# A change to a kernel

A Trainium2 kernel in raw Bass for eight cores. Each change is traced through the code before it is run; then its result is given, and at the end why.

## The inputs

From the reference program:

~~~python
kernel_name = 'mk_hybrid_d2_jaxref_r8_0025a0'
~~~

The reference program's inputs, by name, type and shape, before any split over the cores:

~~~text
L0_attn_a_x: float32 [4, 512, 128]
L0_attn_a_Wq: float32 [128, 128]
L0_attn_a_bq: float32 [128]
L0_attn_a_Wk: float32 [128, 128]
L0_attn_a_bk: float32 [128]
L0_attn_a_Wv: float32 [128, 128]
L0_attn_a_bv: float32 [128]
L0_attn_a_Wo: float32 [128, 128]
L0_attn_a_bo: float32 [128]
L0_attn_b_w_cq: float32 [128, 96]
L0_attn_b_g_qnorm: float32 [96]
L0_attn_b_w_dq_nope: float32 [96, 512]
L0_attn_b_w_dq_rope: float32 [96, 1024]
L0_attn_b_w_ckv: float32 [128, 32]
L0_attn_b_g_kvnorm: float32 [32]
L0_attn_b_w_dk_nope: float32 [32, 512]
L0_attn_b_w_dv: float32 [32, 512]
L0_attn_b_w_krope: float32 [128, 64]
L0_attn_b_w_imp: float32 [128, 1]
L0_attn_b_w_selk: float32 [128, 1536]
L0_attn_b_w_selv: float32 [128, 512]
L0_attn_b_w_wink: float32 [128, 1536]
L0_attn_b_w_winv: float32 [128, 512]
L0_attn_b_w_gate: float32 [128, 3]
L0_attn_b_w_proj: float32 [512, 128]
L0_ffn_n1_w: float32 [128]
L0_ffn_n2_w: float32 [128]
L0_ffn_wq: float32 [128, 128]
L0_ffn_wk: float32 [128, 128]
L0_ffn_wv: float32 [128, 128]
L0_ffn_wo: float32 [128, 128]
L0_ffn_qn_w: float32 [8]
L0_ffn_kn_w: float32 [8]
L0_ffn_gate_w: float32 [4, 128]
L0_ffn_e0_up: float32 [256, 128]
L0_ffn_e0_down: float32 [128, 256]
L0_ffn_e1_w1: float32 [256, 128]
L0_ffn_e1_w2: float32 [256, 128]
L0_ffn_e1_down: float32 [128, 256]
L0_ffn_e2_l1: float32 [256, 128]
L0_ffn_e2_l2: float32 [256, 256]
L0_ffn_e2_l3: float32 [256, 256]
L0_ffn_e2_l4: float32 [128, 256]
L0_ffn_e3_down: float32 [128, 128]
L0_ffn_e3_up: float32 [256, 128]
L0_ffn_e3_out: float32 [128, 256]
L1_attn_a_Wq: float32 [128, 128]
L1_attn_a_bq: float32 [128]
L1_attn_a_Wk: float32 [128, 128]
L1_attn_a_bk: float32 [128]
L1_attn_a_Wv: float32 [128, 128]
L1_attn_a_bv: float32 [128]
L1_attn_a_Wbeta: float32 [128, 128]
L1_attn_a_bbeta: float32 [128]
L1_attn_a_Walpha: float32 [128, 128]
L1_attn_a_balpha: float32 [128]
L1_attn_b_w_qkv: float32 [128, 3072]
L1_attn_b_w_gates: float32 [128, 16]
L1_attn_b_w_out: float32 [1024, 128]
L1_ffn_weight: float32 [128, 128]
L1_ffn_bias: float32 [128]
~~~

## The kernel

This version passes the check below. Parts that the changes do not touch are left out, as marked.

~~~python
from contextlib import ExitStack
import numpy as np
from concourse import mybir
F32 = mybir.dt.float32
BF16 = mybir.dt.bfloat16
ALU = mybir.AluOpType
ACT = mybir.ActivationFunctionType
AX = mybir.AxisListType
P = 128
BATCH, SEQ, D = 4, 512, 128
CORES = 8
NT = SEQ // P
NG = 4
# ... lines 14 to 82 left out
def linear_attention(nc, m, x, weights, tables):
# ... lines 84 to 87 left out
    with ExitStack() as ctx:
        s, used = sems(nc, ctx, "lin", LN_SEMS + "consts swapped x_in tables_in rest_in wqkv_in rows_in ones q_clear k_clear v_clear "
                       "proj low exps high phi vcopy turned laid "
                       "scores masked state_sum state numden numden_out den_turned den_eps rden rden_wide spread normed "
                       "out_sum residual")
        with nc.Block() as block:
# ... lines 94 to 109 left out
            def _(pe):
# ... lines 111 to 126 left out
                def turn(g):
                    for k, pad in enumerate((m.Kp, m.Qp)):
# ... lines 129 to 135 left out
                        mm.then_inc(s["turned"], 1)
# ... lines 137 to 181 left out
                        turn(g + 2)
                    if g + 2 == NG:
                        pe.wait_ge(s["laid"], 2 * NG)
                        for t in range(NT):
                            pe.matmul(m.ps[7][:, t * P:(t + 1) * P], m.ones[0:1, 0:P],
                                      m.w["a_brow"][:, 384:512], start=(t == 0), stop=False,
                                      skip_group_check=True)
                    values(g)
                pe.wait_ge(m.other_weights, 16)
                project(pe, m, s, m.ps[7], m.w["a_wo"], started=True)
            @block.scalar
            def _(act):
                act.wait_ge(s["ones"], 1)
                warm(act, m, ACT.Sqrt)
                ln_scalar(act, m, s)
                warm(act, m, ACT.Exp)
                ln_copy(act, m, s, 0)
                act.wait_ge(s["v_clear"], 4)
                for t in range(NT):
                    act.wait_ge(s["low"], t + 1)
                    act.activation(m.B1[:, t, :], m.B1[:, t, :], ACT.Exp).then_inc(s["exps"], 1)
                    act.wait_ge(s["high"], t + 1)
                    act.copy(m.Vp[:, t, :, 0:8], heads8(m.ps[1 + t][:, 256:384])).then_inc(s["vcopy"], 1)
                def lay(g):
                    act.wait_ge(s["turned"], 2 * g + 1)
                    act.copy(keys_of(g), m.ps[6][:]).then_inc(s["laid"], 1)
                    act.wait_ge(s["turned"], 2 * g + 2)
                    act.copy(m.QTall[:, g, :], m.ps[7][:]).then_inc(s["laid"], 1)
                lay(0)
                lay(1)
                for g in range(NG):
                    if g + 2 < NG:
                        lay(g + 2)
                    take_numden(act, m, s, g, turned_first=g == NG - 1)
            @block.vector
            def _(dve):
                dve.memset(m.ones[:], 1.0).then_inc(s["ones"], 1)
                dve.memset(m.Qp[:], 0.0).then_inc(s["q_clear"], 1)
                dve.wait_ge(s["x_in"], 16)
                ln_vector(dve, m, s)
                dve.wait_ge(s["q_clear"], 1)
                dve.wait_ge(s["k_clear"], 1)
                dve.wait_ge(s["tables_in"], 16)
                def phi(t):
                    dve.wait_ge(s["exps"], t + 1)
                    dve.wait_ge(s["high"], t + 1)
                    for k, pad in enumerate((m.Qp, m.Kp)):
                        r = slice(P * k, P * k + P)
                        dve.tensor_tensor(pad[:, t, :, 0:8], heads8(m.B1[:, t, r]),
                                          heads8(m.B2[:, t, r]), ALU.add).then_inc(s["phi"], 1)
                for t in range(NT):
                    dve.wait_ge(s["proj"], t + 1)
                    dve.tensor_scalar(m.B1[:, t, :], m.ps[1 + t][:, 0:256], 0.0, None,
                                      ALU.min).then_inc(s["low"], 1)
                    dve.tensor_scalar(m.B2[:, t, :], m.ps[1 + t][:, 0:256], 0.0, None,
                                      ALU.max).then_inc(s["high"], 1)
                    if t:
                        phi(t - 1)
                phi(NT - 1)
                def masks(g):
                    if g >= 2:
                        dve.wait_ge(s["numden"], g - 1)
                    dve.wait_ge(s["state_sum"], g + 1)
                    dve.tensor_tensor(m.S[:, g % 2, :, :],
                                      m.ps[4][:, 0:3 * P].rearrange("p (c n) -> p c n", c=3),
                                      m.t["block"].unsqueeze(1).to_broadcast([P, 3, P]), ALU.mult
                                      ).then_inc(s["state"], 1)
                    dve.wait_ge(s["scores"], g + 1)
                    for j in range(4):
                        dve.tensor_tensor(weights_of(g, j).rearrange("p (c i) -> p c i", c=NT),
                                          m.ps[j][:].rearrange("p (c i) -> p c i", c=NT),
                                          m.t["upto"].unsqueeze(1).to_broadcast([P, NT, P]),
                                          ALU.mult).then_inc(s["masked"], 1)
                masks(0)
                masks(1)
                for g in range(NG):
                    invert(dve, m, s, g, 1e-6, from_bank=g == NG - 1)
                    if g + 2 < NG:
                        masks(g + 2)
                    if g + 1 == NG:
# ... lines 262 to 267 stand in the diff
            @block.gpsimd
            def _(pool):
                pool.memset(m.Kp[:], 0.0).then_inc(s["k_clear"], 1)
                pool.memset(m.Vp[:, :, :, 0:8], 0.0).then_inc(s["v_clear"], 1)
                pool.memset(m.Vp[:, :, :, 8:9], 1.0).then_inc(s["v_clear"], 1)
                pool.memset(m.Vp[:, :, :, 9:32], 0.0).then_inc(s["v_clear"], 1)
                pool.memset(m.NM[:], 0.0).then_inc(s["v_clear"], 1)
                pool.wait_ge(s["tables_in"], 16)
                pool.tensor_copy(m.identb[:], m.t["ident"]).then_inc(s["consts"], 1)
                pool.tensor_copy(m.mask_qk[:], m.t["mask_qk"]).then_inc(s["consts"], 1)
                pool.tensor_copy(m.mask_kq[:], m.t["mask_kq"])
                for g in range(NG - 1):
                    widen(pool, m, s, g)
                    scale_nums(pool, m, s, g)
        retire(m, ctx, used)
def flat(x):
    return x[:].rearrange("p t d -> p (t d)")
def heads8(x):
    return x.rearrange("p (h d) -> p h d", d=8)
def tile4(padded, t, g):
    return padded[:, t, 4 * g:4 * g + 4, :].rearrange("p h d -> p (h d)")
def take_numden(act, m, s, g, turned_first=False):
    if turned_first:
# ... lines 291 to 303 stand in the diff
        dens = small
    dve.reciprocal(small, dens).then_inc(s["rden"], 1)
def widen(engine, m, s, g):
    engine.wait_ge(s["rden"], g + 1)
    engine.tensor_copy(m.A[:].rearrange("p (n r) -> p n r", r=32), m.g16b[:].unsqueeze(2).to_broadcast([P, 16, 32])
# ... lines 309 to 318 stand in the diff
    act.activation(m.scratch[:, place:place + 1], m.ones[:, 0:1], func)
def keep_warm(pe, m, bank, times):
    for _ in range(times):
        pe.matmul(bank[:, 0:P], m.ident, m.X[:, 0, :], start=True, stop=True)
def project(pe, m, s, bank, weights, started=False):
    for g in range(NG):
        pe.wait_ge(s["normed"], g + 1)
        for t in range(NT):
            mm = pe.matmul(bank[:, t * P:(t + 1) * P], m.Aall[:, g, t * P:(t + 1) * P],
                           weights[:, g * P:(g + 1) * P], start=(g == 0 and t == 0 and not started),
                           stop=(g == NG - 1), skip_group_check=True)
    mm.then_inc(s["out_sum"], 1)
WIDTH = [SEQ - t * P for t in range(NT)]
UNITS = [[(0, 0)], [(1, 0), (3, 384)], [(2, 0)]]
UNIT_AT = [0, 512, 1024]
KEYS_AT = [0, 512, 1024, 512 + 384]
HEAD_COLS = 1280
def unit_cols(u):
    return sum(WIDTH[kt] for kt, _ in UNITS[u])
RMS_SEMS = "sq_sum sq_mean sq_std sq_rstd h_ready h_turned h_laid "
FFN_EPS = 1.1920929e-07
def rms_scalar_sum(act, m, s, after=None):
    for t in range(NT):
        if after:
            act.wait_ge(s[after], t + 1)
        act.activation(m.B1[:, t, 0:P], m.Y[:, t, :], ACT.Square, accum_out=m.sq[:, t:t + 1]
                       ).then_inc(s["sq_sum"], 1)
def rms_scalar_root(act, m, s):
    act.wait_ge(s["sq_mean"], 1)
    act.activation(m.std[:], m.var[:], ACT.Sqrt).then_inc(s["sq_std"], 1)
def rms_vector(dve, m, s):
    dve.wait_ge(s["sq_sum"], NT)
    dve.tensor_scalar(m.var[:], m.sq[:], 1.0 / D, FFN_EPS, ALU.mult, ALU.add).then_inc(s["sq_mean"], 1)
    dve.wait_ge(s["sq_std"], 1)
    dve.reciprocal(m.rstd[:], m.std[:]).then_inc(s["sq_rstd"], 1)
    dve.wait_ge(s["sq_rstd"], 1)
    for t in range(NT):
        dve.tensor_scalar(m.H[:, t, :], m.Y[:, t, :], m.rstd[:, t:t + 1], None, ALU.mult
                          ).then_inc(s["h_ready"], 1)
def rms_tensor(pe, m, s, bank):
    for t in range(NT):
        pe.wait_ge(s["h_ready"], t + 1)
        pe.transpose(m.ps[bank][:, t * P:(t + 1) * P], m.H[:, t, :], m.ident).then_inc(s["h_turned"], 1)
def rms_lay(act, m, s, bank, weight):
    act.wait_ge(s["h_turned"], NT)
    act.activation(m.YT[:], m.ps[bank][:], ACT.Copy, scale=weight).then_inc(s["h_laid"], 1)
PART_COLS, MAX_COL = 64, 32
FIRST_PAIRS = 4
HEAD_PAIRS = 8
MAX_UNITS = [[(0, 0), (2, 128)], [(3, 0)], [(1, 0)]]
def q_slots(q):
    return (q[:, :, 0:24].rearrange("p n (r d) -> p n r d", d=8),
            q[:, :, 40:56].rearrange("p n (r d) -> p n r d", d=8), q[:, :, 24:32])
def k_slots(k):
    return (k[:, :, 8:56].rearrange("p n (r s) -> p n r s", s=16)[:, :, :, 0:8],
            k[:, :, 0:64].rearrange("p n (r s) -> p n r s", s=32)[:, :, :, 16:24], k[:, :, 0:8])
def pair_items():
    early = [("max", pair, u) for pair in (0, 1) for u in range(3)]
    for pair in range(HEAD_PAIRS):
        for u in range(3):
            early.append(("score", pair, u))
            if pair + 2 < HEAD_PAIRS:
                early.append(("max", pair + 2, u))
    return early
PAIR_ITEMS = pair_items()
PAIR_ITEM_AT = {item: n for n, item in enumerate(PAIR_ITEMS)}
def pair_turns():
    order = [("k", 0), ("q", 0), ("k", 1), ("q", 1), ("k", 2), ("max", 0), ("q", 2)]
    for pair in range(HEAD_PAIRS - 1):
        order += [("k", pair + 3)] if pair + 3 < HEAD_PAIRS else []
        order += [("max", pair + 1)]
        order += [("q", pair + 3)] if pair + 3 < HEAD_PAIRS else []
    return order
TURNS = pair_turns()
TURN_AT = {turn: i for i, turn in enumerate(TURNS)}
TURN_BANK = [4 + i % 2 if i < 13 else 4 for i in range(len(TURNS))]
TURN_BEFORE = [max([k for k in range(i) if TURN_BANK[k] == TURN_BANK[i]], default=None) for i in range(len(TURNS))]
LAID = ["laid_by_vector" if what == "q" and pair > 2 else "laid" for what, pair in TURNS]
LAID_COUNT = [LAID[:i + 1].count(LAID[i]) for i in range(len(TURNS))]
def wait_laid(pe, s, i):
# ... lines 399 to 402 left out
def ffn_attention(nc, m):
    q_parts, k_parts = (x[:].rearrange("p t h d -> p (t h d)").bitcast(BF16).rearrange("p (n c) -> p n c", c=PART_COLS)
                        for x in (m.Qp, m.Kp))
    wide = m.Q[:].rearrange("p n c -> p (n c)").bitcast(BF16).rearrange("p (n c) -> p n c", c=SEQ)
    queries, keys = m.QB, wide
    flat_b = [b[:].rearrange("p t c -> p (t c)") for b in (m.B1, m.B2)]
# ... lines 409 to 416 left out
    with ExitStack() as ctx:
        s, used = sems(nc, ctx, "fat", "ln_stats ln_aggr ln_var ln_norms ln_std ln_rstd h_ready h_turned h_laid y_ready "
                       "proj squared vcopy head_sum head_mean head_std head_rstd qk_weight normed_qk weighted cleared "
                       "hi_q hi_k rest_q rest_k mid_q mid_k split turned laid laid_by_vector max_scores maxed "
                       "scores probs cut numden numden_out den_turned rden rden_wide spread normed out_sum residual")
        with nc.Block() as block:
# ... lines 423 to 449 left out
            def _(pe):
# ... lines 451 to 456 left out
                def turn(what, pair):
# ... lines 458 to 468 left out
                    mm.then_inc(s["turned"], 1)
# ... lines 470 to 495 left out
                def second(pair, u):
# ... lines 497 to 500 left out
                    for n, (kt, at) in enumerate(UNITS[u]):
                        for h in range(2):
                            r = slice(64 * h, 64 * h + 64)
                            mm = pe.matmul(banks[:, h, at:at + WIDTH[kt]], keys[r, pair, kt * P:(kt + 1) * P],
                                           queries[r, pair, kt * P:SEQ], start=(n == 0), stop=True, skip_group_check=True)
                    mm.then_inc(s["scores"], 1)
                def values(g, tiles):
                    if g:
                        pe.wait_ge(s["numden_out"], g)
                    for kt in tiles:
                        pe.wait_ge(s["cut"], 4 * (2 * g + 1) + (1, 2, 4, 3)[kt])
                        for n in range(4 * g, 4 * g + 4):
                            mm = pe.matmul(m.ps[5][32 * (n % 4):32 * (n % 4) + 32, kt * P:SEQ], m.Vp[:, kt, n, :],
# ... lines 514 to 555 left out
            def _(act):
# ... lines 557 to 571 left out
                def lay(what, pair):
                    i = TURN_AT[what, pair]
                    act.wait_ge(s["turned"], i + 1)
# ... lines 575 to 617 left out
            def _(dve):
# ... lines 619 to 643 left out
                                      ).then_inc(s["head_mean"], 1)
                def norm_heads(half):
                    r = slice(64 * half, 64 * half + 64)
                    dve.wait_ge(s["head_std"], half + 1)
                    dve.reciprocal(flat(m.hsum)[:, r], m.hstd[:, r]).then_inc(s["head_rstd"], 1)
                    dve.wait_ge(s["head_rstd"], half + 1)
                    for t in (2 * half, 2 * half + 1):
                        dve.wait_ge(s["vcopy"], t + 1)
                        dve.tensor_tensor(qk[:, :, t, :, :],
                                          m.ps[1 + t][:, 0:256].rearrange("p (n j d) -> p n j d", j=2, d=8),
                                          m.hsum[:, t, :].rearrange("p (n j) -> p n j", j=2).unsqueeze(3)
                                          .to_broadcast([P, 16, 2, 8]), ALU.mult).then_inc(s["normed_qk"], 1)
                head_sums(0)
                norm_heads(0)
                head_sums(1)
                norm_heads(1)
                dve.wait_ge(s["normed_qk"], NT)
                dve.wait_ge(s["qk_weight"], 1)
                dve.wait_ge(s["cleared"], 3)
                def split(n, part):
                    hi_q, _, _ = q_slots(q_parts[:, part, :])
                    rows = part.stop - part.start
                    q = qk_flat[:, 0, part, :]
                    dve.tensor_tensor(q, q, m.g16[:, 0:8].unsqueeze(1).to_broadcast([P, rows, 8]), ALU.mult
                                      ).then_inc(s["weighted"], 1)
                    dve.wait_ge(s["weighted"], n + 1)
                    dve.tensor_copy(hi_q, q.unsqueeze(2).to_broadcast([P, rows, 3, 8])).then_inc(s["hi_q"], 1)
                    dve.wait_ge(s["hi_q"], n + 1)
                    dve.tensor_tensor(rest[:, 0, part, :], q, q_parts[:, part, 8:16], ALU.subtract
                                      ).then_inc(s["rest_q"], 1)
                def split_keys(n, part):
                    dve.wait_ge(s["hi_k"], n + 1)
                    dve.tensor_tensor(rest[:, 1, part, :], qk_flat[:, 1, part, :], k_parts[:, part, 8:16],
                                      ALU.subtract).then_inc(s["rest_k"], 1)
                def split_low(n, part):
                    _, _, lo_q = q_slots(q_parts[:, part, :])
                    _, _, lo_k = k_slots(k_parts[:, part, :])
                    dve.wait_ge(s["mid_q"], n + 1)
                    dve.wait_ge(s["rest_q"], n + 1)
                    dve.tensor_tensor(lo_q, rest[:, 0, part, :], q_parts[:, part, 48:56], ALU.subtract
                                      ).then_inc(s["split"], 1)
                    dve.wait_ge(s["mid_k"], n + 1)
                    dve.wait_ge(s["rest_k"], n + 1)
                    dve.tensor_tensor(lo_k, rest[:, 1, part, :], k_parts[:, part, 48:56], ALU.subtract
                                      ).then_inc(s["split"], 1)
                def largest(pair, u):
                    dve.wait_ge(s["max_scores"], 3 * pair + u + 1)
                    for i, at in MAX_UNITS[u]:
                        dve.tensor_reduce(q_parts[:, 8 * pair + 2 * i:8 * pair + 2 * i + 2, MAX_COL:MAX_COL + 1],
                                          pair_banks(m, ("max", pair, u))[:, :, at:at + (i + 1) * P], AX.X, ALU.max,
                                          negate=True).then_inc(s["maxed"], 1)
                def lay_queries(pair):
                    i = TURN_AT["q", pair]
                    dve.wait_ge(s["turned"], i + 1)
                    dve.tensor_copy(queries[:, pair, :], m.ps[TURN_BANK[i]]).then_inc(s[LAID[i]], 1)
                split(0, sets[0])
                split_keys(0, sets[0])
                split_low(0, sets[0])
                split(1, sets[1])
                for u in range(3):
                    largest(0, u)
                split_keys(1, sets[1])
                for u in range(3):
                    largest(1, u)
                split_low(1, sets[1])
                for pair in range(HEAD_PAIRS):
                    ahead, new = pair + 2 < HEAD_PAIRS, pair + 3 < HEAD_PAIRS
                    if ahead:
                        largest(pair + 2, 0)
                        largest(pair + 2, 1)
                    if new:
                        lay_queries(pair + 3)
                    if ahead:
                        largest(pair + 2, 2)
                    if pair in (3, 5, 7):
                        invert(dve, m, s, (pair - 3) // 2)
                    if pair in (4, 6):
                        turn_back(dve, m, s, (pair - 4) // 2)
                turn_back(dve, m, s, NG - 2)
                invert(dve, m, s, NG - 1, from_bank=True)
# ... lines 724 to 729 stand in the diff
                dve.tensor_tensor(m.Y[:, :, 32:P], m.Y[:, :, 32:P],
                                  m.ps[0][:].rearrange("p (t d) -> p t d", t=NT)[:, :, 32:P],
                                  ALU.add).then_inc(s["residual"], 1)
        retire(m, ctx, used)
HIDDEN = [
    ("e1v_0", (), "f_e1_w2", 0, ACT.Copy), ("e1v_1", (), "f_e1_w2", 128, ACT.Copy),
    ("e1g_0", (), "f_e1_w1", 0, ACT.Silu), ("e1g_1", (), "f_e1_w1", 128, ACT.Silu),
    ("e0_0", (), "f_e0_up", 0, ACT.Gelu), ("e0_1", (), "f_e0_up", 128, ACT.Gelu),
    ("e2a_0", (), "f_e2_l1", 0, ACT.Gelu), ("e2a_1", (), "f_e2_l1", 128, ACT.Gelu),
    ("e3a", (), "f_e3_dn", 0, ACT.Gelu),
    ("e2b_0", ("e2a_0", "e2a_1"), "f_e2_l2", 0, ACT.Gelu),
    ("e2b_1", ("e2a_0", "e2a_1"), "f_e2_l2", 128, ACT.Gelu),
    ("e3b_0", ("e3a",), "f_e3_up", 0, ACT.Gelu), ("e3b_1", ("e3a",), "f_e3_up", 128, ACT.Gelu),
    ("e2c_0", ("e2b_0", "e2b_1"), "f_e2_l3", 0, ACT.Gelu),
    ("e2c_1", ("e2b_0", "e2b_1"), "f_e2_l3", 128, ACT.Gelu),
]
TILE = {h[0]: n for n, h in enumerate(HIDDEN)}
EXPERT_OUT = [(8, 1, ("e1g_0", "e1g_1"), "f_e1_dn"), (10, 0, ("e0_0", "e0_1"), "f_e0_dn"),
              (13, 3, ("e3b_0", "e3b_1"), "f_e3_out"), (14, 2, ("e2c_0", "e2c_1"), "f_e2_l4")]
FLOAT_MAX = float(np.finfo(np.float32).max)
def experts(nc, m, quantize_weight):
    with ExitStack() as ctx:
        s, used = sems(nc, ctx, "moe", RMS_SEMS + "gate_sum logits gmax gshift gexp gsum grec probs gt "
                       "eq eqlow rank_terms rank kept topsum topeps toprec weights hidden_sum hidden gated out_sum "
                       "mixed residual chain weight_ready weight_turned weight_laid")
        with nc.Block() as block:
            @block.sync
            def _(sp):
                clear_stale(sp, m)
            @block.tensor
            def _(pe):
                keep_warm(pe, m, m.ps[5], 10)
                rms_tensor(pe, m, s, 0)
                pe.wait_ge(s["h_laid"], 1)
                outs = list(EXPERT_OUT)
                done = 0
                for n, (name, sources, w, at, func) in enumerate(HIDDEN):
                    if n >= 6:
                        pe.wait_ge(s["hidden"], n - 5)
                    for k, src in enumerate(sources or (None,)):
                        if src:
                            pe.wait_ge(s["hidden"], TILE[src] + 1)
                        rhs = m.hid[:, TILE[src], :] if src else m.YT[:]
                        mm = pe.matmul(m.ps[n % 6][:], m.w[w][:, 256 * k + at:256 * k + at + P], rhs,
                                       start=(k == 0), stop=(k == max(len(sources), 1) - 1))
                    mm.then_inc(s["hidden_sum"], 1)
                    if n == 0:
                        for t in range(NT):
                            mm = pe.matmul(m.ps[7][:, 4 * t:4 * t + 4], m.YT[:, t * P:(t + 1) * P],
                                           m.w["f_gate"], start=True, stop=True)
                        mm.then_inc(s["gate_sum"], 1)
                    while outs and outs[0][0] == n:
                        _, e, (a, b), w = outs.pop(0)
                        pe.wait_ge(s["hidden"], max(TILE[a], TILE[b]) + 1)
                        if e == 1:
                            pe.wait_ge(s["gated"], 2)
                        if done == 0:
                            pe.wait_ge(s["logits"], 1)
                        if done >= 2:
                            pe.wait_ge(s["mixed"], 4 * (done - 1))
                        for t in range(NT):
                            r = slice(t * P, (t + 1) * P)
                            pe.matmul(m.ps[6 + done % 2][:, r], m.hid[:, TILE[a], r], m.w[w][:, 0:P],
                                      start=(t == 0), stop=False, skip_group_check=True)
                            mm = pe.matmul(m.ps[6 + done % 2][:, r], m.hid[:, TILE[b], r],
                                           m.w[w][:, P:256], start=False, stop=True,
                                           skip_group_check=True)
                        mm.then_inc(s["out_sum"], 1)
                        done += 1
                if quantize_weight:
                    pe.wait_ge(s["weight_ready"], 1)
                    pe.wait_ge(s["hidden"], len(HIDDEN))
                    pe.transpose(m.ps[0][:, 0:P], m.PT[:, 0, P:2 * P], m.ident).then_inc(s["weight_turned"], 1)
            @block.scalar
            def _(act):
                rms_scalar_sum(act, m, s)
                rms_scalar_root(act, m, s)
                warm(act, m, ACT.Exp)
                rms_lay(act, m, s, 0, m.w["f_n2"])
                for n, (name, sources, w, at, func) in enumerate(HIDDEN):
                    if n == 2:
                        act.wait_ge(s["gshift"], 1)
                        act.activation(m.g16b[:], m.g16[:], ACT.Exp).then_inc(s["gexp"], 1)
# ... lines 813 to 821 left out
            def _(dve):
# ... lines 823 to 834 left out
                dve.tensor_reduce(m.g4[:], te(m.g16b), AX.X, ALU.add).then_inc(s["gsum"], 1)
# ... lines 836 to 838 left out
                dve.tensor_tensor(te(m.g16), te(m.g16b), over(m.g4b[:]), ALU.mult
# ... lines 840 to 854 left out
                dve.tensor_reduce(m.g16b[:], m.g64[:].rearrange("p (n f) -> p n f", f=4), AX.X,
                                  ALU.add).then_inc(s["rank"], 1)
                dve.wait_ge(s["rank"], 1)
                dve.scalar_tensor_tensor(m.top[:], m.g16b[:], 1.5, m.g16[:], ALU.is_lt, ALU.mult
# ... lines 859 to 869 left out
                for n, (_, e, _, _) in enumerate(EXPERT_OUT):
                    if e == 1:
# ... lines 872 to 877 left out
                        if quantize_weight:
                            quantize(dve, s["chain"], s["weight_ready"], m.w["q_w"], m.PT[:, 0, P:2 * P],
                                     [m.PT[:, i, 0:P] for i in range(4)], m.small, P)
# ... lines 881 to 948 left out
def latent_attention(nc, m, mw):
    scale = 96 ** -0.5
    X = m.banks[:, 0:4, :]
    with ExitStack() as ctx:
        s, used = sems(nc, ctx, "mla", LN_SEMS + "weights chain latent copied squares means roots rroots scalar_normed vector_normed "
                       "turned laid krope rope_parts k_ready k_copied gate_sum gates_in gate_mean gmax gexp gates imp kept places onehot "
# ... lines 955 to 957 left out
                       "picked_sum picked_rden picked_scaled ks_parts ks_ready num_out den_out rden rden_wide spread "
                       "part normed joined last out_sum residual")
# ... lines 960 to 963 left out
        def wait_filled(engine, item):
            engine.wait_ge(s["filled"], ITEM_AT[item] + 1)
        def wait_taken(engine, item):
            who, count = TOOK[ITEM_AT[item]]
            engine.wait_ge(s[who], count)
# ... lines 969 to 985 left out
        def wait_all_moved(engine, kind, times):
            for j in range(4):
                engine.wait_ge(moved(kind, j), times)
# ... lines 989 to 992 left out
        with nc.Block() as block:
# ... lines 994 to 1024 left out
            def _(pe):
# ... lines 1026 to 1028 left out
                def put(item):
# ... lines 1030 to 1052 left out
                    elif kind == "before":
                        pe.wait_ge(s["kept"], 1)
                        pe.matmul(bank[:, KEEP:2 * KEEP], m.ident, m.t["iota"], start=True, stop=True, skip_group_check=True)
                        pe.matmul(bank[:, 0:4], m.t["before"], m.small[:, 20:24], start=False, stop=False, skip_group_check=True)
                        for t in range(1, NT):
                            mm = pe.matmul(bank[:, t:4], m.ones[:], m.small[:, 20:24 - t], start=False, stop=True,
# ... lines 1059 to 1111 left out
                def scores(n, u, parts):
# ... lines 1113 to 1121 left out
                    for part in parts:
                        if part == 3:
                            wait_taken(pe, ("turn", n))
                        for at_piece, (kt, at) in enumerate(UNITS[u]):
                            for j in range(4):
                                r = slice(32 * j, 32 * j + 32)
                                keys = k_part(n, part)[r, kt * P:(kt + 1) * P] if part < 3 else m.onesb[r, :]
                                queries = q_part(g, part)[r, kt * P:SEQ] if part < 3 else m.AUG[n % 2][r, kt * P:SEQ]
# ... lines 1130 to 1133 left out
                def values(n, u, tiles, last):
# ... lines 1135 to 1143 left out
                    for kt in tiles:
                        at = dict(UNITS[u])[kt]
                        for bank in (4, 5) if n == LAST else (4,):
                            for j in range(4):
                                mm = pe.matmul(m.ps[bank][32 * j:32 * j + 32, kt * P:SEQ],
# ... lines 1149 to 1153 left out
                def denominators(n):
                    pe.wait_ge(s["summed"], 3 * n + 3)
                    for j in range(4):
                        mm = pe.matmul(m.ps[5][32 * j:32 * j + 32, P:SEQ], m.ones[:, 0:32], m.den_sum[:, j, P:SEQ],
# ... lines 1158 to 1164 left out
                def latents():
# ... lines 1166 to 1184 left out
                    mm.then_inc(s["turned"], 1)
                def gate_means():
                    pe.wait_ge(s["gates_in"], 1)
                    for t in range(NT):
                        mm = pe.matmul(m.ps[3][:, 272:275], m.ones[:], m.small[:, 4 * t:4 * t + 3], start=(t == 0),
# ... lines 1190 to 1227 left out
                for g in range(NG):
                    pe.wait_ge(s["normed"], min(2 * g + 2, n))
                    pe.wait_ge(s["joined"], g + 1)
                    for t in range(NT):
                        pe.matmul(m.ps[0][:, t * P:(t + 1) * P], m.Aall[:, g, t * P:(t + 1) * P],
# ... lines 1233 to 1241 left out
            def _(act):
# ... lines 1243 to 1304 left out
                def take_num(n):
                    act.wait_ge(s["read"], 3 * n + 3)
                    if n >= 2:
                        act.wait_ge(s["normed"], n - 1)
# ... lines 1309 to 1312 left out
                for t in (0, 1):
                    act.activation(m.B2[:, t, 0:96], m.ps[1][:, t * P:t * P + 96], ACT.Square,
                                   accum_out=m.small[:, 24 + t:25 + t]).then_inc(s["squares"], 1)
                    act.activation(m.B2[:, t, 96:P], m.ps[1][:, t * P + 96:(t + 1) * P], ACT.Square,
                                   accum_out=m.small[:, 28 + t:29 + t]).then_inc(s["squares"], 1)
                act.wait_ge(s["means"], 2)
                act.activation(m.small[:, 40:48], m.small[:, 32:40], ACT.Sqrt).then_inc(s["roots"], 1)
                act.wait_ge(s["rroots"], 1)
                for t in (0, 1):
                    for cols, at in ((slice(0, 96), 56), (slice(96, P), 60)):
                        act.activation(m.H[:, t, cols], m.ps[1][:, t * P + cols.start:t * P + cols.stop], ACT.Copy,
                                       scale=m.small[:, at + t:at + t + 1]).then_inc(s["scalar_normed"], 1)
                act.wait_ge(s["turned"], 1)
                act.activation(m.NCT, m.ps[7][:], ACT.Copy, scale=m.w["m_gqkv"]).then_inc(s["laid"], 1)
                warm(act, m, ACT.Exp)
                for item in OPENING:
# ... lines 1329 to 1332 left out
                    if item == ("latent", 0):
                        act.wait_ge(s["gmax"], 1)
                        act.activation(m.small[:, 52:55], m.small[:, 48:51], ACT.Exp, bias=m.small[:, 51:52]
# ... lines 1336 to 1364 left out
            def _(dve):
                def take(item):
# ... lines 1367 to 1396 left out
                    elif kind == "before":
                        dve.tensor_copy(m.own[:, 16:20], bank[:, 0:4]).then_inc(s["places"], 1)
                        dve.wait_ge(s["places"], 1)
                        for t in range(NT):
                            dve.tensor_scalar(m.onehot[:, t, :].rearrange("p (r k) -> p r k", k=KEEP),
                                              bank[:, KEEP:2 * KEEP].unsqueeze(1).to_broadcast([P, 4, KEEP]),
                                              m.own[:, 16 + t:17 + t], m.small[:, 20 + t:21 + t], ALU.is_equal, ALU.mult
# ... lines 1404 to 1426 left out
                def invert(n):
                    dve.wait_ge(s["read"], 3 * n + 3)
                    if n:
                        dve.wait_ge(s["spread"], n)
                    dve.transpose(m.turned, m.ps[5]).then_inc(s["den_out"], 1)
                    dve.wait_ge(s["den_out"], n + 1)
                    dens = m.turned.rearrange("p (n r) -> p n r", r=32)[:, :, 0]
                    dve.reciprocal(m.g16b[:], dens).then_inc(s["rden"], 1)
                def turn_back(n):
                    dve.wait_ge(s["rden"], n + 1)
                    dve.tensor_copy(m.turned.rearrange("p (n r) -> p n r", r=32),
                                    m.g16b[:].unsqueeze(2).to_broadcast([P, 16, 32])).then_inc(s["rden_wide"], 1)
                    dve.wait_ge(s["rden_wide"], n + 1)
                    if n >= 2:
                        dve.wait_ge(s["normed"], n - 1)
                    dve.transpose(m.dens[n % 2], m.turned).then_inc(s["spread"], 1)
# ... lines 1443 to 1455 left out
                def squares():
                    dve.wait_ge(s["latent"], NT)
                    dve.tensor_copy(m.R[:, 0:2 * P], m.ps[3][:, 0:2 * P]).then_inc(s["copied"], 1)
                    dve.wait_ge(s["copied"], 1)
                    for t in (2, 3):
                        for cols, at in ((slice(0, 96), 24), (slice(96, P), 28)):
                            tile = m.R[:, (t - 2) * P + cols.start:(t - 2) * P + cols.stop]
                            dve.scalar_tensor_tensor(m.B2[:, t, cols], tile, 1.0, tile, ALU.mult, ALU.mult,
                                                     accum_out=m.small[:, at + t:at + t + 1]).then_inc(s["squares"], 1)
                def means():
                    dve.wait_ge(s["squares"], 8)
                    dve.tensor_scalar(m.small[:, 32:36], m.small[:, 24:28], 1.0 / 96, MLA_EPS, ALU.mult, ALU.add
                                      ).then_inc(s["means"], 1)
                    dve.tensor_scalar(m.small[:, 36:40], m.small[:, 28:32], 1.0 / 32, MLA_EPS, ALU.mult, ALU.add
# ... lines 1470 to 1474 left out
                def norm_latents():
                    dve.wait_ge(s["roots"], 1)
                    dve.reciprocal(m.small[:, 56:64], m.small[:, 40:48]).then_inc(s["rroots"], 1)
                    dve.wait_ge(s["rroots"], 1)
                    for t in (2, 3):
                        for cols, at in ((slice(0, 96), 56), (slice(96, P), 60)):
                            dve.tensor_scalar(m.H[:, t, cols], m.R[:, (t - 2) * P + cols.start:(t - 2) * P + cols.stop],
                                              m.small[:, at + t:at + t + 1], None, ALU.mult).then_inc(s["vector_normed"], 1)
                def spread_key(half):
                    r = slice(32 * half, 32 * half + 32)
                    dve.wait_ge(s["k_ready"], half + 1)
                    dve.tensor_copy(m.K1B[r, :, :], m.KR[half][r, :].unsqueeze(1).to_broadcast([32, 4, SEQ])
# ... lines 1487 to 1493 left out
                def largest_gate():
                    dve.wait_ge(s["gate_mean"], 1)
                    link(dve.tensor_scalar(m.small[:, 48:51], m.ps[3][:, 272:275], 1.0 / SEQ, None, ALU.mult))
                    dve.tensor_reduce(m.small[:, 51:52], m.small[:, 48:51], AX.X, ALU.max, negate=True
                                      ).then_inc(s["gmax"], 1)
                def scale_gates():
                    dve.wait_ge(s["gexp"], 1)
                    link(dve.tensor_reduce(m.small[:, 55:56], m.small[:, 52:55], AX.X, ALU.add))
                    link(dve.reciprocal(m.small[:, 16:17], m.small[:, 55:56]))
                    dve.tensor_scalar(m.gates[:], m.small[:, 52:55], m.small[:, 16:17], None, ALU.mult
# ... lines 1504 to 1511 left out
                def rank(t):
                    r, mine = slice(t * P, (t + 1) * P), m.own[:, t:t + 1]
                    link(dve.tensor_scalar(m.R[:, t * P:SEQ], m.imp[:, t * P:SEQ], mine, 0.0, ALU.is_gt, ALU.add,
                                           accum_out=m.own[:, 4 + t:5 + t]))
                    if t:
                        link(dve.tensor_scalar(m.R[:, 0:t * P], m.imp[:, 0:t * P], mine, 0.0, ALU.is_ge, ALU.add,
                                               accum_out=m.own[:, 8 + t:9 + t]))
                    link(dve.scalar_tensor_tensor(m.R[:, r], m.imp[:, r], mine, m.t["below"], ALU.is_equal, ALU.mult,
                                                  accum_out=m.own[:, 12 + t:13 + t]))
                def keep():
                    link(dve.tensor_tensor(m.own[:, 4:8], m.own[:, 4:8], m.own[:, 12:16], ALU.add))
                    link(dve.tensor_tensor(m.own[:, 5:8], m.own[:, 5:8], m.own[:, 9:12], ALU.add))
                    dve.tensor_scalar(m.small[:, 20:24], m.own[:, 4:8], KEEP - 0.5, None, ALU.is_lt).then_inc(s["kept"], 1)
# ... lines 1525 to 1533 left out
                dve.tensor_copy(m.small[:, 0:16].rearrange("p (t e) -> p t e", e=4)[:, :, 0:3],
# ... lines 1535 to 1582 left out
                dve.wait_ge(s["spread"], n + 1)
                dve.tensor_tensor(m.nums[n % 2], m.nums[n % 2], m.dens[n % 2], ALU.mult).then_inc(s["last"], 1)
# ... lines 1585 to 1587 left out
            def _(pool):
# ... lines 1589 to 1601 left out
                def add(n, u):
                    pool.wait_ge(s["cut"], cuts_count(n, u))
                    for kt, at in UNITS[u]:
                        if kt == 0:
                            continue
                        to = m.den_sum[:, :, kt * P:SEQ]
                        before = m.probs[0][:, :, P:SEQ] if kt == 1 else to
# ... lines 1609 to 1614 left out
                def norm(n):
                    g, x = QUADS[n]
                    num, den = m.nums[n % 2], m.dens[n % 2]
                    pool.wait_ge(s["spread"], n + 1)
                    pool.wait_ge(s["num_out"], n + 1)
                    if x == LATENT:
                        pool.tensor_tensor(m.Aall[:, g, :], num, den, ALU.mult).then_inc(s["normed"], 1)
                    else:
                        pool.tensor_tensor(num, num, den, ALU.mult).then_inc(s["part"], 1)
                        pool.wait_ge(s["part"], g + 1)
                        pool.tensor_tensor(m.Aall[:, g, :], m.Aall[:, g, :], num, ALU.add).then_inc(s["normed"], 1)
                def join(g):
                    pool.wait_ge(s["normed"], 2 * g + 1 if g else 2)
                    wait_taken(pool, ("picked", g))
                    pool.tensor_tensor(m.Aall[:, g, :], m.Aall[:, g, :], m.picked_probs, ALU.add).then_inc(s["joined"], 1)
# ... lines 1630 to 1654 left out
def gated_attention(nc, m):
# ... lines 1656 to 1658 left out
    b.logits, b.abs = m.B1, m.B2
    b.kbias = m.A[:, 0:P]
# ... lines 1661 to 1665 left out
    with ExitStack() as ctx:
# ... lines 1667 to 1669 left out
        with nc.Block() as block:
# ... lines 1671 to 1725 left out
            def _(act):
# ... lines 1727 to 1733 left out
                for k, to in enumerate((b.qT, b.kT)):
                    act.wait_ge(s["heads"], k + 1)
                    act.activation(to, m.ps[1 + k][:], ACT.Identity, scale=scale,
                                   bias=m.small[:, k:k + 1]).then_inc(s["heads_laid"], 1)
# ... lines 1738 to 1741 left out
                act.activation(m.small[:, 32:48], m.small[:, 16:32], ACT.Exp).then_inc(s["curves"], 1)
                for h in range(2):
                    act.wait_ge(s["decay_sum"], h + 1)
                    for c in range(NT):
                        n = 2 * c + h
                        act.activation(b.decay[:, h, c * P:(c + 1) * P],
                                       m.ps[3 + h][:, c * P:(c + 1) * P], ACT.Exp,
                                       bias=m.small[:, 48 + n:49 + n]).then_inc(s["decay"], 1)
            @block.vector
            def _(dve):
# ... lines 1752 to 1756 left out
                dve.tensor_scalar(m.small[:, 0:2], m.w["g_bcol"], scale, None, ALU.mult
# ... lines 1758 to 1790 left out
                link(dve.tensor_copy(m.small[:, 16:32], m.ps[7][:, 0:16]))
                dve.tensor_scalar(m.small[:, 48:56], m.small[:, 16:24], -1.0, None, ALU.mult
                                  ).then_inc(s["cum_laid"], 1)
                link(dve.tensor_reduce(sums(m.own[:, 8:16]), per_head(b.beta), AX.X, ALU.add))
                link(dve.tensor_scalar(m.small[:, 8:16], m.own[:, 8:16], 1.0 / 64, None, ALU.mult))
                dve.wait_ge(s["copied"], 2 * NT)
                dve.tensor_tensor(per_head(b.vmean), per_head(b.v),
                                  sums(m.small[:, 8:16]).unsqueeze(3).to_broadcast([P, NT, 2, 64]),
# ... lines 1799 to 1802 left out
                for c in range(NT - 1):
                    for h in range(2):
# ... lines 1805 to 1809 left out
                        else:
                            dve.wait_ge(s["state"], n - 1)
                            dve.scalar_tensor_tensor(b.state[q, c + 1, :], b.state[q, c, :],
                                                     m.small[q, 40 + n:41 + n], new, ALU.mult, ALU.add
# ... lines 1814 to 1820 left out
                for c in range(1, NT):
                    for h in range(2):
                        n, q = 2 * c + h, slice(64 * h, 64 * h + 64)
                        dve.scalar_tensor_tensor(m.X[:, c, q],
                                                 m.ps[7 * h][:, c * P + 64 * h:c * P + 64 * h + 64],
                                                 m.small[:, 32 + n:33 + n], m.X[:, c, q], ALU.mult,
# ... lines 1827 to 1863 left out
def quantized_linear(nc, m, sw=None, out_row=None):
    x, tiles = (m.X, NT) if out_row is None else (m.XS, QT)
    cols, half = tiles * P, tiles * P // HALVES
    with ExitStack() as ctx:
        s, used = sems(nc, ctx, "fp6", LN_SEMS + "weights chain ready turned laid out_sum residual")
        with nc.Block() as block:
# ... lines 1870 to 1880 left out
            def _(dve):
                ln_vector(dve, m, s, x, tiles)
                dve.wait_ge(s["ln_y"], tiles)
                quantize(dve, s["chain"], s["ready"], flat(m.Y)[:, 0:cols], m.H.rearrange("p t d -> p (t d)")[:, 0:cols],
                         [m.PT[:, n, :] for n in range(4)], m.small, cols, HALVES)
# ... lines 1886 to 1891 left out
            def _(pe):
# ... lines 1893 to 1896 left out
                for h in range(HALVES):
# ... lines 1898 to 1900 left out
                    mm.then_inc(s["turned"], 1)
# ... lines 1902 to 1908 left out
            def _(act):
                ln_scalar(act, m, s, tiles)
                for h in range(HALVES):
                    act.wait_ge(s["turned"], h + 1)
# ... lines 1913 to 1929 left out
def capped_attention(nc, m):
    b = Named()
    b.w = m.hid[:, 0:6, :].rearrange("p n c -> p (n c)").rearrange("p (g c) -> p g c", g=PAIRS)
    b.q = [m.B1[:, n, :] for n in range(2)]
# ... lines 1934 to 1937 left out
    b.gate, b.den = m.A[:, 0:256], m.A[:, 256:512]
    b.rden = [m.R[:, 0:256], m.R[:, 256:512]]
# ... lines 1940 to 1949 left out
    with ExitStack() as ctx:
        s, used = sems(nc, ctx, "cap", LN_SEMS + "picks own_x own_y own_turned own_yt gate_sum gates qk qk_laid v v_laid "
                       "scores tanhs probs masked nums dens num_out den rden spread normed "
                       "out_sum residual")
        with nc.Block() as block:
# ... lines 1955 to 1963 left out
            def _(pe):
# ... lines 1965 to 2012 left out
                def denominators(i):
# ... lines 2014 to 2024 left out
                    mm.then_inc(s["dens"], 1)
                def spread(g):
# ... lines 2027 to 2036 left out
                    mm.then_inc(s["spread"], 1)
                def output(g):
                    pe.wait_ge(s["normed"], g + 1)
# ... lines 2040 to 2056 left out
                for g in range(PAIRS):
# ... lines 2058 to 2066 left out
                    if g == PAIRS - 2:
                        for early in range(4):
                            spread(early)
                for g in range(4):
                    output(g)
                for g in range(4, PAIRS):
                    spread(g)
# ... lines 2074 to 2077 left out
            def _(act):
# ... lines 2079 to 2087 left out
                for g in range(PAIRS):
                    if g >= 3:
                        act.wait_ge(s["nums"], g - 2)
                        act.wait_ge(s["dens"], (g - 3) // 2 + 1)
# ... lines 2092 to 2106 left out
            def _(dve):
# ... lines 2108 to 2136 left out
                def invert_half(half):
                    dve.wait_ge(s["dens"], 2 * half + 2)
# ... lines 2139 to 2144 left out
                def normalise(g):
                    dve.wait_ge(s["spread"], g % 2 + 3 if g < 4 else g + 1)
                    dve.wait_ge(s["num_out"], g + 1)
                    dve.tensor_tensor(b.num[:, g, :], b.num[:, g, :], spread_of(g), ALU.mult).then_inc(s["normed"], 1)
# ... lines 2149 to 2178 left out
def more_memory(sb, m, b12):
# ... lines 2180 to 2182 left out
    m.QB = sb("QB", [P, 8, SEQ], BF16)
    wide = sb("probs", [P, 3, 3, SEQ])
# ... lines 2185 to 2187 left out
    m.Aall = sb("Aall", [P, NG, SEQ])
    m.g16, m.g16b, m.top = (sb(n, [P, 16]) for n in ("g16", "g16b", "top"))
    m.g64, m.g64b = (sb(n, [P, 64]) for n in ("g64", "g64b"))
    m.g4, m.g4b = (sb(n, [P, 4]) for n in ("g4", "g4b"))
    big = sb("big", [P, 15 * SEQ])
    m.big = big
    m.WQT = sb("WQT", [P, P])
    m.hid = big[:].rearrange("p (n c) -> p n c", c=SEQ)
    m.mw = big[:, 0:2 * M_COLS].rearrange("p (n c) -> p n c", c=M_COLS)
    m.K1, m.K1B = sb("K1", [P, 4, SEQ]), sb("K1B", [P, 4, SEQ], BF16)
    m.KW = [m.K1[:], m.Qp[:].rearrange("p t h d -> p (t h d)").rearrange("p (j n) -> p j n", n=SEQ)]
    spread = m.Kp[:].rearrange("p t h d -> p (t h d)").bitcast(BF16).rearrange("p (j n) -> p j n", n=SEQ)
    m.KWB = sb("KWB", [P, 4, SEQ], BF16)
    m.stage, m.latent_stage = [spread[:, 0:3, :], spread[:, 3:6, :]], spread[:, 6, :]
# ... lines 2202 to 2209 left out
    m.turned = big[:, spare + 512 * 6:spare + 512 * 7]
# ... lines 2211 to 2214 left out
    m.nums, m.dens = ([own[:], big[:, spare + 512 * n:spare + 512 * n + 512]] for n, own in ((4, m.A), (5, m.R)))
    m.NM, m.onesb = sb("NM", [P, NT, P], BF16), sb("onesb", [P, P], BF16)
    m.AUG = [sb(f"AUG{n}", [P, SEQ], BF16) for n in range(2)]
    m.scratch = sb("scratch", [P, 8])
    m.small, m.own, m.gates = sb("small", [P, 64]), sb("own", [P, 20]), sb("gates", [P, 3])
# ... lines 2220 to 2222 left out
    m.den_sum = sb("den_sum", [P, 4, SEQ])
    m.KS_blocks = cols[:, 4096 + P:4096 + 4 * P].rearrange("p (n c) -> p n c", c=P)
    m.H2, m.onehot = m.A[:, 0:P], m.Aall[:, 1, :].rearrange("p (t c) -> p t c", t=NT)
def program(nc, x, weights, tables, m_weights, s_weights, out):
    with ExitStack() as ctx:
# ... lines 2228 to 2234 left out
        m.ps = [m.banks[:, i, :] for i in range(8)]
# ... lines 2236 to 2244 left out
        m.YT = sb("YT", [P, SEQ])
# ... lines 2246 to 2248 left out
        m.Q = sb("Q", [P, 2 * NG, SEQ])
        m.QTall = m.Q[:, 0:NG, :]
        b12 = sb("B12", [P, 2 * NT * 256])
        m.B1, m.B2 = (b12[:, 1024 * n:1024 * n + 1024].rearrange("p (t c) -> p t c", t=NT) for n in range(2))
        m.PT = sb("PT", [P, 4, SEQ])
        m.R, m.A = sb("R", [P, SEQ]), sb("A", [P, SEQ])
# ... lines 2255 to 2275 left out
def tables(place):
    i = np.arange(P)
    k, q = i[:, None], i[None, :]
    angle = np.outer(np.arange(SEQ, dtype=np.float32),
# ... lines 2280 to 2296 left out
def kernel(**inputs):
# ... lines 2298 to 2314 left out
    return out.reshape(BATCH, SEQ, D)
# ... lines 2316 to 2358 left out
~~~

## The check

Each version is built for the chip and then run in the instruction-level simulator with its race detector on. The run must end, and the outputs must be finite and agree with the reference within bounds. A version can fail by a data race, a semaphore race, a deadlock, NaN or inf, wrong values, a read of memory that it has not written, or a refusal by the build. The simulator fills memory that was never written with NaN and refuses most reads of bytes that still belong to an earlier tile. The race detector takes semaphore waits and drains, with what follows from them, as order. Queue order serves between TensorE's matmuls and transposes, except in the row-tile case below; on another engine it does not order a compute instruction's write after an earlier compute instruction's read, whatever the distance. It also counts as data races, when nothing orders them, two engines on one PSUM bank and 32-partition quadrant, reads included; two matmuls from different row tiles of one tiling mode into one bank and quadrant; and two Pool instructions in which different Q7 cores both read or both write the same 16 partitions, the cores being counted from each operand's start partition. A wait on an engine's compute instruction covers its earlier compute instructions. Most reads of SBUF or PSUM bytes last written under another tensor's name are refused, padding included.

## Change 1, to the kernel above

~~~diff
--- before.py
+++ after.py
@@ -262,6 +262,7 @@
                         widen(dve, m, s, g)
                     turn_back(dve, m, s, g)
                 dve.wait_ge(s["numden_out"], NG)
+                dve.wait_ge(s["normed"], NG - 1)
                 scale_nums(dve, m, s, NG - 1)
                 dve.wait_ge(s["out_sum"], 1)
                 dve.tensor_tensor(flat(m.X), flat(m.X), m.ps[7][:], ALU.add).then_inc(s["residual"], 1)
@@ -291,13 +292,16 @@
         act.wait_ge(s["den_turned"], g + 1)
     act.wait_ge(s["numden"], g + 1)
     act.copy(m.Aall[:, g, :], m.ps[5][:]).then_inc(s["numden_out"], 1)
+def last_turned(m):
+    return m.B1[:].rearrange("p t c -> p (t c)")[:, 0:SEQ]
 def invert(dve, m, s, g, eps=0.0, from_bank=False):
     dve.wait_ge(s["numden" if from_bank else "numden_out"], g + 1)
-    if g:
+    if g and not from_bank:
         dve.wait_ge(s["normed"], g)
-    dve.transpose(m.R[:], m.ps[5][:] if from_bank else m.Aall[:, g, :]).then_inc(s["den_turned"], 1)
+    turned = last_turned(m) if from_bank else m.R[:]
+    dve.transpose(turned, m.ps[5][:] if from_bank else m.Aall[:, g, :]).then_inc(s["den_turned"], 1)
     dve.wait_ge(s["den_turned"], g + 1)
-    dens, small = m.R[:].rearrange("p (n r) -> p n r", r=32)[:, :, 8], m.g16b[:]
+    dens, small = turned.rearrange("p (n r) -> p n r", r=32)[:, :, 8], m.g16b[:]
     if eps:
         dve.tensor_scalar(small, dens, eps, None, ALU.add).then_inc(s["den_eps"], 1)
         dve.wait_ge(s["den_eps"], g + 1)
@@ -309,10 +313,11 @@
                        ).then_inc(s["rden_wide"], 1)
 def turn_back(dve, m, s, g):
     dve.wait_ge(s["rden_wide"], g + 1)
-    dve.transpose(m.R[:], m.A[:]).then_inc(s["spread"], 1)
+    dve.transpose(last_turned(m) if g == NG - 1 else m.R[:], m.A[:]).then_inc(s["spread"], 1)
 def scale_nums(engine, m, s, g):
     engine.wait_ge(s["spread"], g + 1)
-    engine.tensor_tensor(m.Aall[:, g, :], m.Aall[:, g, :], m.R[:], ALU.mult).then_inc(s["normed"], 1)
+    engine.tensor_tensor(m.Aall[:, g, :], m.Aall[:, g, :], last_turned(m) if g == NG - 1 else m.R[:], ALU.mult
+                         ).then_inc(s["normed"], 1)
 def warm(act, m, func, again=0):
     place = [ACT.Sqrt, ACT.Exp, ACT.Gelu, ACT.Silu].index(func)
     place += 4 * again
@@ -724,6 +729,7 @@
                 widen(dve, m, s, NG - 1)
                 turn_back(dve, m, s, NG - 1)
                 dve.wait_ge(s["numden_out"], NG)
+                dve.wait_ge(s["normed"], NG - 1)
                 scale_nums(dve, m, s, NG - 1)
                 dve.wait_ge(s["out_sum"], 1)
                 dve.wait_ge(s["y_ready"], NT)
~~~

### Trace

1. The diff, hunk by hunk.
 - `linear_attention`, vector queue: `dve.wait_ge(s["normed"], NG - 1)` is added before the last `scale_nums`.
 - New `last_turned(m)`: the first 512 fp32 columns of flattened `m.B1`.
 - `invert`: with `from_bank` the wait on `normed` is dropped, and the transpose target and `dens` move from `m.R` to `last_turned`.
 - `turn_back`: for g = 3 the output moves from `m.R` to `last_turned`.
 - `scale_nums`: for g = 3 the second input moves likewise.
 - `ffn_attention`: the same added wait on `normed`.

2. Shape and legality. `b12` is `[P, 2 * NT * 256]`, so `m.B1` is columns 0 to 1023 as (4, 256). Flattening gives 1024 contiguous columns and the slice keeps 0:512, the shape of `m.R` `[P, SEQ]`. The dtype is F32, the default that `sb` gives `R` as well. `turned.rearrange("p (n r) -> p n r", r=32)[:, :, 8]` is 16 columns, at 8, 40, ..., 488, matching `m.g16b` `[P, 16]`. `scale_nums` takes two SBUF inputs, both from partition 0, so they share a quadrant. The transpose reads PSUM bank 5 and writes SBUF, as before. No allocation grows.

3. Which groups use the new buffer in the linear block? `from_bank=g == NG - 1` is true only for g = 3, and `turn_back` and `scale_nums` also test g == 3. For g = 0, 1, 2 every access stays on `m.R` and the `normed` wait stays for g = 1, 2. In the FFN block the `from_bank=True` call is `invert(dve, m, s, NG - 1, ...)`, again g = 3. The selections agree.

4. Does the dropped wait expose `m.R`? Pool's `scale_nums(2)` reads `m.R`, and previously `normed >= 3` kept invert(3) off it. Now invert(3) writes `B1`, and turn_back(3) writes `B1` too. No write to `m.R` follows turn_back(2) in the printed block. Before the block ends, the new wait on `normed >= 3` covers Pool's read.

5. Does the dropped wait expose `m.g16b`? invert(3) writes `small = m.g16b`. The group-2 reader is Pool's `widen`, which increments `rden_wide` to 3. The vector queue runs turn_back(2), with `wait_ge(s["rden_wide"], 3)`, before invert(3). In the FFN block `turn_back(dve, m, s, NG - 2)` stands directly before the last `invert`. That read is finished.

6. Does it expose `m.A`? `widen(dve, m, s, 3)` writes `m.A`, which turn_back(2) read on VectorE. Queue order alone does not count for a write after a read. But `widen` waits `rden >= 4`, the increment of VectorE's reciprocal(3), which is issued after turn_back(2). A wait on an engine's compute instruction covers its earlier compute instructions, so the read is ordered. Pool's write of `m.A` for group 2 was covered by `rden_wide >= 3`.

7. The new bytes, linear block: earlier users of `B1[:, 0:2, :]`. VectorE writes it with `ALU.min`, ScalarE rewrites it with `Exp`, and `phi(t)` waits `exps` and reads it. Is the phi read ordered before transpose(3), on the same VectorE? phi comes before the masks and before invert(0), whose own `wait_ge(s["den_turned"], 1)` follows. A wait on a later VectorE instruction covers the phi reads. ScalarE's last exp was covered by `exps >= 4`.

8. Could the masked score weights live there? `weights_of` is defined in lines left out. If group 3 had some in `B1`, their readers would be the matmuls of `values(3)`. Transpose(3) waits `numden >= 4`, whose increment signals the last sums in `ps[5]`; TensorE matmuls complete in program order, as the Trainium skill's TensorE page states. Reads for group 3 would therefore be over.

9. Inside group 3. Transpose writes `B1`, then `den_turned >= 4` is waited. With eps, `tensor_scalar` reads `dens` and `den_eps` is waited; without it, the reciprocal reads `dens` directly. `widen` waits `rden >= 4`, which covers that read, and turn_back(3) waits `rden_wide >= 4` before overwriting `B1`. `scale_nums` waits `spread >= 4`. All 512 columns were freshly written, so nothing stale or unwritten is read.

10. Bank 5. Could VectorE now read it beside another engine? ScalarE's `take_numden(3)` in the linear block is called with `turned_first=g == NG - 1` and waits `den_turned >= 4`. Its group-2 copy is behind `numden_out` 3, which the FFN `values` waits for before refilling the bank with `pe.wait_ge(s["numden_out"], g)`; the linear wait is left out, but unchanged. The transpose stays behind `numden >= 4`. FFN's `take_numden` call is left out.

11. Semaphore counts. `normed` gets 1, 2, 3 from Pool in the linear block and 4 from VectorE. Without the old wait, could VectorE's increment stand in for Pool's third and let `project` pass `normed >= 3` early? The added wait on 3 precedes the fourth increment, so each count has one producer. `rden_wide` goes Pool, Pool, Pool, VectorE, with 3 awaited before VectorE adds. `spread`, `rden` and `den_turned` come only from VectorE.

12. Deadlock? The new wait needs Pool's `scale_nums(2)`, which needs `spread >= 3` from turn_back(2), already issued ahead. ScalarE needs `den_turned` 4, also earlier in the vector queue. No cycle appears.

13. FFN use of `B1`. `flat_b` views `B1` and `B2`; the definitions of `qk` and `rest` are in lines left out. The printed steps that use these views are `norm_heads` and the split steps, where `split_keys` waits `hi_k` and `split_low` waits `mid_q` and `mid_k`, all before the loop over pairs in the vector queue. Later VectorE self-waits cover its reads. No printed late step of this block touches `m.B1`; a hidden one cannot be excluded.

14. At the end of the block, `residual` waits `out_sum`, which needs `normed` 4, so the `B1` read precedes it. In the experts block `rms_scalar_sum` writes `B1` while reading `m.Y`, which that final addition produced, so an order between blocks already has to exist.

15. Weighing. The riskiest access is the transpose of group 3 into `B1`; `wait_ge(s["numden" ...], g + 1)` and the earlier vector waits close it for the printed users. The shared `normed` count is closed by the added wait. No fault is found, and the remaining doubt is the unseen FFN use of `B1`. The forecast is a pass.

Verdict before the run: it passes the check (chance of passing: 88 in 100).

### Result

The version passed the check.

## Why change 1 passed

A near version failed with a semaphore race:

~~~text
SemaphoreRace: DVE (I-520) increments semaphore 140:lin_normed from 3 to 4 and is not ordered after PE (I-335)'s wait for it >= 3, which can be met by Pool (I-545) (incremented it to 3) and also by this update: on hardware the wait may pass after either.
~~~

From that version to this one:

~~~diff
--- before.py
+++ after.py
@@ -263,4 +263,5 @@
                     turn_back(dve, m, s, g)
                 dve.wait_ge(s["numden_out"], NG)
+                dve.wait_ge(s["normed"], NG - 1)
                 scale_nums(dve, m, s, NG - 1)
                 dve.wait_ge(s["out_sum"], 1)
@@ -729,4 +730,5 @@
                 turn_back(dve, m, s, NG - 1)
                 dve.wait_ge(s["numden_out"], NG)
+                dve.wait_ge(s["normed"], NG - 1)
                 scale_nums(dve, m, s, NG - 1)
                 dve.wait_ge(s["out_sum"], 1)
~~~

The change drops `if g: dve.wait_ge(s["normed"], g)` for the `from_bank` call. That wait kept the last transpose off `m.R` while Pool's `scale_nums` for group 2 still read it, and it also placed VectorE's own increment of `normed` to 4 after Pool's increment to 3. The data side is kept by giving group 3 its own buffer, `last_turned(m)`. The count side is kept by the added `dve.wait_ge(s["normed"], NG - 1)`, directly before `scale_nums(dve, m, s, NG - 1)`.

The near version lacks exactly that line, in both blocks. Its message names `lin_normed`: VectorE's I-520 raises it "from 3 to 4" and is not ordered after TensorE's wait for `>= 3`, which Pool's I-545 meets. In `project`, `pe.wait_ge(s["normed"], g + 1)` at g = 2 is that wait. Without the line, VectorE's increment could stand in for Pool's, and TensorE could read `m.Aall[:, 2, ...]` unscaled. The rule is that an increment which a `>=` wait does not count, and which could stand in for one that it counts, must be ordered after that wait or after the increments that the wait counts. The message names the linear block only; the FFN line is likely needed for the same reason, since `invert` and `scale_nums` are shared, but its tensor-queue waits are left out.

On a chip. No chip run of this version is shown, and a pass in the simulator leaves that open.

The trace in hindsight. Step 11 decided it: the added wait on 3 precedes VectorE's increment to 4, and the near version's run shows that race when the line is gone. Step 4 gives the buffer reason correctly. Steps 8, 10 and 13 rested on left-out lines: `weights_of`, the FFN `take_numden` call, and the definitions of `qk` and `rest`. The pass settles those doubts for the checker: no unordered or stale use of the `B1` columns, and no collision on bank 5, was reported in either block. Step 14 argued from an order that "already has to exist" and showed no printed line for it; the pass settles that for the checker too.

To carry over. When a buffer wait is removed because the buffer is now separate, check whether it also ordered increments of a semaphore that two engines raise: each increment that a third engine's `>=` wait does not count, and that could stand in for one it counts, must be ordered after that wait or after the increments that the wait counts.
